# A change to a kernel

A Trainium2 kernel in raw Bass. Each change is traced through the code before it is run; then its result is given, and at the end why.

## The inputs

From the reference program:

~~~python
kernel_name = 'mk_adj_ffn_d1_adj_r2_e8e964'
~~~

The reference program's inputs, by name, type and shape:

~~~text
x: float32 [32, 256, 128]
adj: float32 [32, 256, 256]
nodemask: float32 [32, 256]
L0_gnn_W: float32 [128, 128]
L0_gnn_b: float32 [128]
L0_gnn_a1: float32 [128]
L0_gnn_a2: float32 [128]
L0_gnn_att_b: float32 []
L0_ffn_gate_w: float32 [128, 16]
L0_ffn_gate_b: float32 [16]
L0_ffn_w1: float32 [16, 128, 256]
L0_ffn_b1: float32 [16, 256]
L0_ffn_w2: float32 [16, 256, 128]
L0_ffn_b2: float32 [16, 128]
L0_ffn_gamma: float32 [128]
L0_ffn_beta: float32 [128]
~~~

## The kernel

This version passes the check below. Parts that the changes do not touch are left out, as marked.

~~~python
from contextlib import ExitStack
import concourse.bass as bass
from concourse import mybir
F32 = mybir.dt.float32
BF16 = mybir.dt.bfloat16
I32 = mybir.dt.int32
U32 = mybir.dt.uint32
ALU = mybir.AluOpType
ACT = mybir.ActivationFunctionType
AX = mybir.AxisListType.X
P = 128
D = 128
GRAPHS, NODES = 32, 256
TPG = NODES // P
PAIRS = GRAPHS // 2
RSQRT_BITS = 0x5F3759DF
TPP = 2 * TPG
TILES = GRAPHS * TPG
TOKENS = GRAPHS * NODES
XCHUNKS = ((0, 4), (4, 16), (16, 32), (32, 48), (48, 64))
TPX = max(hi - lo for lo, hi in XCHUNKS)
EXPERTS, HID, TOPK = 16, 256, 2
assert EXPERTS == PAIRS
FC = HID // P
BT = 256
TPB = BT // P
IN_RING = 8
RING = 4
NBLK = -(-(TOKENS * TOPK // BT + EXPERTS) // IN_RING) * IN_RING
BTURNS = NBLK // IN_RING
CAP = TOKENS + BT
PAD_ROW = EXPERTS * CAP
TO, WEIGHT, FIRST = D, D + 1, D + 2
RW = D + 3
B1, B2, W2 = HID, HID + FC, HID + FC + D
WCOLS = W2 + FC * D
HA = D + 2
GT = 4
GROUPS = TILES // GT
CRING = 4
CTURNS = GROUPS // CRING
DVE_FROM = 3
LOOP_FROM, LOOP_TO = 4, PAIRS - 2
SCATTERS = TPP * TOPK
EPS = 1e-5
def begun(turn, ago=1):
    return not isinstance(turn, int) or turn >= ago
def valid(pair):
    return not isinstance(pair, int) or 0 <= pair < PAIRS
def build(nc, x, adj, nodemask, gnn_w, gnn_b, gnn_a1, gnn_a2, att_b, gate_w, gate_b, experts, gamma, beta, out):
    ctx = ExitStack()
    with ctx:
        def sb(name, shape, dt=F32):
            return ctx.enter_context(nc.sbuf_tensor(name, shape, dt))
        def sem(name):
            return ctx.enter_context(nc.semaphore(name))
        sorted_x = nc.dram_tensor("sorted_x", (PAD_ROW + BT, RW), F32, kind="Internal").ap()
        token_y = nc.dram_tensor("token_y", (TOKENS * TOPK, D), F32, kind="Internal").ap()
        ident = sb("ident", [P, P])
        before = sb("before", [P, P], BF16)
        ones = sb("ones", [P, P], BF16)
        ones_f = sb("ones_f", [P, P])
# ... lines 63 to 67 left out
        neg_half = sb("neg_half", [P, TPX])
        eps_t = sb("eps_t", [P, 1])
        w_raw = sb("w_raw", [D, D])
        mask_rows = sb("mask_rows", [TILES, P])
        vec = sb("vec", [P, 4])
        a1_bc = sb("a1_bc", [P, P])
        w_aug = sb("w_aug", [P, HA])
        u1_bc = sb("u1_bc", [P, P])
        h_bias = sb("h_bias", [1, HA])
        att_b_sb = sb("att_b_sb", [1, 1])
        gate_w_sb = sb("gate_w_sb", [D, EXPERTS])
        gate_b_bc = sb("gate_b_bc", [P, EXPERTS])
        gamma_bc = sb("gamma_bc", [P, D])
        beta_bc = sb("beta_bc", [P, D])
        mask_t = sb("mask_t", [P, TILES])
        mask_sq = sb("mask_sq", [P, TILES])
        xmid = sb("xmid", [P, TILES, D])
# ... lines 85 to 91 left out
        xnT = sb("xnT", [P, TPP * P])
# ... lines 93 to 96 left out
        st2 = sb("st2", [P, TPP, 6])
        mv2 = sb("mv2", [P, TPP, 2])
        rs2 = sb("rs2", [P, 2, TPP])
        var_eps = sb("var_eps", [P, 2, TPP])
        bits = sb("bits", [P, 2, TPP], I32)
        newton = sb("newton", [P, 4, TPP])
        lead = sb("lead", [P, TPP])
        xrow = sb("xrow", [P, 2, TOPK, TPP, RW])
        xn2 = sb("xn2", [P, TPP, D])
        xn2T = sb("xn2T", [P, TPP * P])
        logits = sb("logits", [P, TPP, EXPERTS])
        m8 = sb("m8", [P, TPP, 8])
        i8 = sb("i8", [P, TPP, 8], U32)
        onehot = sb("onehot", [P, TPP, TOPK, EXPERTS])
# ... lines 111 to 137 left out
        psum = ctx.enter_context(nc.psum_tensor("psum", [P, 8, 512], F32))
        xT_ps, adjT_ps, h_ps, s1_ps, agg_ps, route_ps = (
            psum[:, 0, :], psum[:, 1:3, :], psum[:, 3, :], psum[:, 4, :], psum[:, 5:7, :], psum[:, 7, :])
        agg_v = agg_ps[:, :, 0:TPG * (D + 1)].rearrange("p g (t c) -> p g t c", c=D + 1)
        h_v = h_ps[:, 0:TPG * HA].rearrange("p (t c) -> p t c", c=HA)
        gate_v = route_ps[:, 0:TPP * EXPERTS].rearrange("p (t e) -> p t e", e=EXPERTS)
        rank_v = route_ps[:, TPP * EXPERTS:2 * TPP * EXPERTS].rearrange("p (t e) -> p t e", e=EXPERTS)
        total_v = route_ps[:, 2 * TPP * EXPERTS:(2 * TPP + 1) * EXPERTS]
        weights_in, consts_in, late_in, w2_in = (
            sem("weights_in"), sem("consts_in"), sem("late_in"), sem("w2_in"))
        const_done = sem("const_done")
        pool_step, dve_step = sem("pool_step"), sem("dve_step")
        setup_pe, setup_dve = sem("setup_pe"), sem("setup_dve")
        x_in = [sem(f"x_in{c}") for c in range(len(XCHUNKS))]
        adj_in_s = [sem(f"adj_in{p}") for p in range(2)]
        stats1, rstd1_done, xn_done = sem("stats1"), sem("rstd1_done"), sem("xn_done")
        xT_done, xT_copied = sem("xT_done"), sem("xT_copied")
# ... lines 155 to 159 left out
        x2T_done, x2T_copied, gate_done = sem("x2T_done"), sem("x2T_copied"), sem("gate_done")
# ... lines 161 to 175 left out
        def free_after(i, slot):
            return 16 * SCATTERS * ((i - slot) // 2)
        x_v = x.rearrange("g (t p) c -> p (g t) c", p=P)
        out_v = out.rearrange("g (t p) c -> p (g t) c", p=P)
        adj_v = adj.rearrange("g (t p) n -> g p t n", p=P)
        token_v = token_y.rearrange("(t p k) c -> p t k c", p=P, k=TOPK)
        block = ctx.enter_context(nc.Block())
        @block.sync
        def _(sp):
            for dst, src in ((w_raw[:, :], gnn_w), (vec[:, 0:1], gnn_a1.rearrange("(p a) -> p a", a=1)),
                             (vec[:, 1:2], gnn_a2.rearrange("(p a) -> p a", a=1)),
                             (vec[:, 2:3], gnn_b.rearrange("(p a) -> p a", a=1)),
                             (h_bias[:, 0:D], gnn_b.rearrange("(a c) -> a c", a=1)),
                             (att_b_sb[:, :], att_b.rearrange("(a c) -> a c", a=1))):
                sp.dma_start(dst, src).then_inc(weights_in, 16)
            sp.dma_start(mask_rows[:, :], nodemask.rearrange("g (t p) -> (g t) p", p=P)).then_inc(consts_in, 16)
            def load_adj(i):
                for p in range(2):
                    if begun(i):
                        sp.wait_ge(adjT_g, 2 * i + p - 1)
                    sp.dma_start(adj_in[:, p, :, :], adj_v[2 * i + p, :, :, :]).then_inc(adj_in_s[p], 16)
            def load_w2(e):
                sp.dma_start(w2[:, bass.ds(e, 1), :], experts[bass.ds(e, 1), :, W2:WCOLS].rearrange("a p c -> p a c")
                             ).then_inc(w2_in, 16)
            load_adj(0)
            for dst, src in ((gate_w_sb[:, :], gate_w), (gate_b_bc[:, :], gate_b.partition_broadcast(P)),
                             (gamma_bc[:, :], gamma.partition_broadcast(P)),
                             (beta_bc[:, :], beta.partition_broadcast(P))):
                sp.dma_start(dst, src).then_inc(late_in, 16)
            load_w2(0)
            with sp.Fori(1, PAIRS) as i:
                load_adj(i)
                load_w2(i)
            sp.dma_start(sorted_x[PAD_ROW:PAD_ROW + BT, :].rearrange("(p t) c -> p t c", t=TPB),
                         pad_rows[:, :, :]).then_inc(filled, 16)
            sp.wait_ge(fill_done, 1)
            for e in range(0, EXPERTS, 2):
                row = sp.value_load(fill_row[0:1, e:e + 1], min_val=0, max_val=PAD_ROW - BT)
                sp.dma_start(sorted_x[bass.ds(row, BT), :].rearrange("(p t) c -> p t c", t=TPB),
                             pad_rows[:, :, :]).then_inc(filled, 16)
            sp.wait_ge(table_done, 1)
            def load_block(k, q):
                b = k * IN_RING + q
# ... lines 219 to 237 left out
            for q in range(RING):
                sp.wait_ge(yb_out[q], 16 * TPB * NBLK // RING)
            def load_group(k, q):
                g = k * CRING + q
                if begun(k):
                    sp.wait_ge(added, g - CRING + 1)
                sp.dma_start(got[:, q, :, :, :], token_v[:, bass.ds(g * GT, GT), :, :]).then_inc(got_in[q], 16)
            for q in range(CRING):
                load_group(0, q)
# ... lines 247 to 249 left out
            for q in range(CRING):
                sp.wait_ge(res_out[q], 16 * CTURNS)
        @block.gpsimd
        def _(pool):
            g = nc.gpsimd
            g.memset(ident[:, :], 0.0).then_inc(pool_step, 1)
            g.memset(before[:, :], 1.0).then_inc(pool_step, 1)
            g.memset(pad_rows[:, :, :], 0.0).then_inc(pool_step, 1)
            g.memset(ones[:, :], 1.0).then_inc(const_done, 1)
            g.memset(ones_f[:, :], 1.0).then_inc(const_done, 1)
            g.memset(neg_half[:, :], -0.5).then_inc(const_done, 1)
            g.memset(eps_t[:, :], EPS).then_inc(const_done, 1)
            for k in range(TOPK):
                g.memset(xrow[:, :, k, :, FIRST], 1.0 - k).then_inc(const_done, 1)
            pool.wait_ge(pool_step, 3)
            g.affine_select(out=ident[:, :], in_=ident[:, :], compare_op=ALU.not_equal, fill=1.0, base=0,
                            pattern=[[-1, P]], channel_multiplier=1).then_inc(const_done, 1)
            g.affine_select(out=before[:, :], in_=before[:, :], compare_op=ALU.is_gt, fill=0.0, base=0,
                            pattern=[[1, P]], channel_multiplier=-1).then_inc(const_done, 1)
            for dst, pattern, base, by_partition in (
                    (iota_e[:, :], [[1, EXPERTS]], 0, 0), (iota_p[:, :], [[0, 1]], 0, 1),
                    (first_row[:, :], [[CAP, EXPERTS]], 0, 0), (result_row[:, :, :], [[1, TOPK], [2 * P, TILES]], 0, 2),
                    (pad_rows[:, :, TO], [[2, TPB]], 2 * TOKENS, 2 * TPB)):
                g.iota(dst, pattern=pattern, base=base, channel_multiplier=by_partition,
                       allow_small_or_imprecise_dtypes=True).then_inc(const_done, 1)
            def rstd1_of(c):
                lo, hi = XCHUNKS[c]
                pool.wait_ge(stats1, c + 1)
                g.tensor_scalar(rs1[:, lo:hi], mv1[:, lo:hi, 1], EPS, None, ALU.add).then_inc(pool_step, 1)
                g.tensor_scalar(shift1[:, 0, lo:hi], mv1[:, lo:hi, 0], -1.0, None, ALU.mult).then_inc(pool_step, 1)
                pool.wait_ge(pool_step, 3 + 3 * c + 2)
# ... lines 281 to 284 left out
            def scatter(slot):
                for t in range(TPP):
                    for k in range(TOPK):
                        pool.indirect_dma_start(
                            sorted_x, bass.IndirectOffsetOnAxis(ap=rows[:, slot, t, k:k + 1], axis=0),
                            xrow[:, slot, k, t, :], None).then_inc(scattered[slot], 16)
            def turn(i, slot):
                pool.wait_ge(xrow_done, i + 1)
                pool.wait_ge(rows_done, i + 1)
                pool.sem_inc(pool_passed, 1)
                scatter(slot)
# ... lines 296 to 308 left out
            def finish(k, q):
                i = k * CRING + q
                pool.wait_ge(z_done, i + 1)
                g.tensor_tensor(z[:, q, :, :], z[:, q, :, :], gamma_bc[:, None, :].broadcast_to([P, GT, D]), ALU.mult
                                ).then_inc(scaled, 1)
                if begun(k):
                    pool.wait_ge(res_out[q], 16 * k)
                pool.wait_ge(scaled, i + 1)
                g.tensor_tensor(res[:, q, 0:DVE_FROM, :], z[:, q, 0:DVE_FROM, :], xmid[:, bass.ds(i * GT, DVE_FROM), :],
                                ALU.add).then_inc(res_done, 1)
            for q in range(CRING):
                finish(0, q)
            with pool.Fori(1, CTURNS) as k:
                for q in range(CRING):
                    finish(k, q)
        @block.scalar
        def _(act):
            def load_x(c):
                lo, hi = XCHUNKS[c]
                act.dma_start(xmid[:, lo:hi, :], x_v[:, lo:hi, :]).then_inc(x_in[c], 16)
            load_x(0)
            act.wait_ge(weights_in, 16 * 6)
            load_x(1)
            def norm1(i):
                act.wait_ge(rstd1_done, i + 1)
                if begun(i):
                    act.wait_ge(xT_done, i)
                for t in range(TPP):
                    tile = bass.ds(i * TPP + t, 1)
                    last = act.activation(xn[:, t, :], xmid[:, tile, :].rearrange("p a c -> p (a c)"), ACT.Identity,
                                          bias=shift1[:, 1, tile], scale=rstd1[:, tile])
                last.then_inc(xn_done, 1)
            def transposed2(i):
                act.wait_ge(x2T_done, i + 1)
                if begun(i):
                    act.wait_ge(gate_done, i)
                act.copy(xn2T[:, :], xT_ps).then_inc(x2T_copied, 1)
            def keep(i, slot):
                if begun(i, 2):
                    act.wait_ge(scattered[slot], free_after(i, slot))
                act.copy(xrow[:, slot, :, :, TO], result_row[:, :, bass.ds(i * TPP, TPP)])
                act.copy(xrow[:, slot, :, :, 0:D], xn2[:, None, :, :].broadcast_to([P, TOPK, TPP, D])).then_inc(x_kept, 1)
            def weigh(i, slot):
                act.wait_ge(chosen_done, i + 1)
                for k in range(TOPK):
                    last = act.activation(xrow[:, slot, k, :, WEIGHT], lead[:, :], ACT.Sigmoid, scale=1.0 - 2.0 * k)
                last.then_inc(xrow_done, 1)
            def transposed(i):
                act.wait_ge(xT_done, i + 1)
                if begun(i):
                    act.wait_ge(h_g, 2 * i)
                act.copy(xnT[:, :], xT_ps).then_inc(xT_copied, 1)
            def keep_h(i, p, slot):
                act.wait_ge(h_g, 2 * i + p + 1)
                if begun(i, 2):
                    act.wait_ge(agg_g, 2 * i + p - 3)
                act.copy(h_sb[:, slot, p, :, :], h_v).then_inc(h_sb_g, 1)
            def sigmoids(i, slot):
                act.wait_ge(s1_done, i + 1)
# ... lines 368 to 375 left out
            def norm2(i):
                act.wait_ge(rstd2_done, i + 1)
                if begun(i):
                    act.wait_ge(x2T_done, i)
                    act.wait_ge(x_kept, i)
                for t in range(TPP):
                    last = act.activation(xn2[:, t, :], xmid[:, bass.ds(i * TPP + t, 1), :].rearrange("p a c -> p (a c)"),
                                          ACT.Identity, bias=rs2[:, 1, t:t + 1], scale=rs2[:, 0, t:t + 1])
                last.then_inc(xn2_done, 1)
            def turn(m, slot):
                if valid(m + 1):
                    keep_h(m + 1, 0, 1 - slot)
                if valid(m - 2):
                    transposed2(m - 2)
                if valid(m + 2):
                    norm1(m + 2)
                if valid(m + 1):
                    keep_h(m + 1, 1, 1 - slot)
                    sigmoids(m + 1, 1 - slot)
                if valid(m + 2):
                    transposed(m + 2)
                if valid(m - 2):
                    keep(m - 2, slot)
                if valid(m - 1):
                    norm2(m - 1)
                if valid(m - 2):
                    weigh(m - 2, slot)
            act.wait_ge(const_done, 13)
            norm1(0)
            for c in range(2, len(XCHUNKS)):
                load_x(c)
            transposed(0)
            for m in range(-1, LOOP_FROM):
                turn(m, m % 2)
# ... lines 410 to 439 left out
            def deviation(k, q):
                act.wait_ge(y_done, k * CRING + q + 1)
                act.activation(rs3[:, q, 0, :], mv3[:, q, :, 1], ACT.Sqrt, bias=eps_t[:, :]).then_inc(std_done, 1)
# ... lines 443 to 452 left out
            def store_group(k, q):
                g = k * CRING + q
                act.wait_ge(res_done, g + 1)
                act.wait_ge(dve_added, g + 1)
                act.dma_start(out_v[:, bass.ds(g * GT, GT), :], res[:, q, :, :]).then_inc(res_out[q], 16)
# ... lines 458 to 472 left out
        def _(dve):
            v = nc.vector
            steps = [0]
            def step(instruction):
                instruction.then_inc(dve_step, 1)
                steps[0] = steps[0] + 1
                return steps[0]
            def setup():
                dve.wait_ge(weights_in, 16 * 6)
                v.tensor_copy(a1_bc[:, :], vec[:, 0:1].broadcast_to([P, P])).then_inc(setup_dve, 1)
                v.tensor_tensor(vec[:, 3:4], vec[:, 0:1], vec[:, 1:2], ALU.add).then_inc(setup_dve, 1)
                v.memset(h_bias[:, D:D + 1], 1.0).then_inc(setup_dve, 1)
                v.memset(w_aug[:, D:D + 1], 0.0).then_inc(setup_dve, 1)
                dve.wait_ge(const_done, 13)
                step(v.tensor_copy(count[:, :], first_row[:, :]))
                dve.wait_ge(setup_pe, 1)
                n = step(v.tensor_copy(mask_t[:, :], psum[:, 1, 0:TILES]))
                v.tensor_copy(w_aug[:, 0:D], psum[:, 0, 0:P]).then_inc(setup_dve, 1)
                v.tensor_copy(w_aug[:, D + 1:D + 2], psum[:, 0, P:P + 1]).then_inc(setup_dve, 1)
                v.tensor_copy(u1_bc[:, :], psum[:, 0, 2 * P:3 * P]).then_inc(setup_dve, 1)
                v.tensor_tensor(h_bias[:, D + 1:D + 2], psum[0:1, 0, P + 1:P + 2], att_b_sb[:, :], ALU.add
                                ).then_inc(setup_dve, 1)
                dve.wait_ge(dve_step, n)
                step(v.tensor_tensor(mask_sq[:, :], mask_t[:, :], mask_t[:, :], ALU.mult))
            def stats_of(c):
                lo, hi = XCHUNKS[c]
                dve.wait_ge(x_in[c], 16)
                if c:
                    dve.wait_ge(stats1, c)
                for t in range(lo, hi):
                    n = step(v.bn_stats(st1[:, t - lo, :], xmid[:, t, :]))
                dve.wait_ge(dve_step, n)
                for t in range(lo, hi):
                    last = v.bn_aggr(mv1[:, t, :], st1[:, t - lo, :])
                last.then_inc(stats1, 1)
            def attend(i, p, t):
                if t == 0:
                    dve.wait_ge(adjT_g, 2 * i + p + 1)
                    dve.wait_ge(sig_g, 2 * i + p + 1)
                last = v.scalar_tensor_tensor(
                    out=att[:, p, t, :], in0=adjT_ps[:, p, t * NODES:(t + 1) * NODES],
                    scalar=mask_t[:, bass.ds((2 * i + p) * TPG + t, 1)], in1=sig[:, p, t, :], op0=ALU.mult, op1=ALU.mult)
                if t == TPG - 1:
                    last.then_inc(att_g, 1)
            def by_graph(cols, i):
                return cols[:, bass.ds(i * TPP, TPP)].rearrange("p (g t) -> p g t", t=TPG)
            def row_numbers(i):
                dve.wait_ge(rank_done, i + 1)
                return step(v.tensor_tensor(row_of[:, :, :], rank_v, count[:, None, :].broadcast_to([P, TPP, EXPERTS]),
                                            ALU.add))
            def pick(n):
                dve.wait_ge(dve_step, n)
                v.tensor_tensor(count[:, :], count[:, :], total_v, ALU.add).then_inc(ranks_used, 1)
                return step(v.tensor_tensor(picked[:, :, :, :], onehot[:, :, :, :],
                                            row_of[:, :, None, :].broadcast_to([P, TPP, TOPK, EXPERTS]), ALU.mult))
            def place(i, slot, n):
                if begun(i, 2):
                    dve.wait_ge(scattered[slot], free_after(i, slot))
                dve.wait_ge(dve_step, n)
                with nc.allow_low_precision(reason="whole numbers below 2**24 are summed in float32, then stored as int32"):
                    v.tensor_reduce(rows[:, slot, :, :], picked[:, :, :, :], axis=AX, op=ALU.add).then_inc(rows_done, 1)
            def residual_and_place(m, slot):
                i, res, put, now = m - 1, valid(m - 1), valid(m - 3), valid(m)
                if res:
                    dve.wait_ge(agg_g, 2 * i + 2)
                    n = step(v.tensor_tensor(den[:, 0, :, :], agg_v[:, :, :, D], by_graph(mask_t, i), ALU.mult))
                if res:
                    dve.wait_ge(dve_step, n)
                    n = step(v.tensor_scalar(den[:, 1, :, :], den[:, 0, :, :], 1e-8, None, ALU.add))
                if res:
                    dve.wait_ge(dve_step, n)
                    n = step(v.reciprocal(den[:, 2, :, :], den[:, 1, :, :]))
                if now:
                    attend(m, 0, 0)
                if res:
                    dve.wait_ge(dve_step, n)
                    n = step(v.tensor_tensor(den[:, 3, :, :], den[:, 2, :, :], by_graph(mask_sq, i), ALU.mult))
                if put:
                    r = row_numbers(m - 3)
                if res:
                    dve.wait_ge(dve_step, n)
                    for t in range(TPP):
                        row = xmid[:, bass.ds(i * TPP + t, 1), :].rearrange("p a c -> p (a c)")
                        ins = v.scalar_tensor_tensor(out=row, in0=agg_v[:, t // TPG, t % TPG, 0:D],
                                                     scalar=den[:, 3, t // TPG, t % TPG:t % TPG + 1],
                                                     in1=row, op0=ALU.mult, op1=ALU.add)
                    ins.then_inc(xmid_done, 1)
                if put:
                    r = pick(r)
                if now:
                    attend(m, 0, 1)
                if put:
                    place(m - 3, slot, r)
            def variance_and_attention(m):
                i, var, now, n = m - 1, valid(m - 1), valid(m), None
                if var:
                    dve.wait_ge(xmid_done, i + 1)
                    dve.sem_inc(dve_passed, 1)
                    for t in range(TPP):
                        n = step(v.bn_stats(st2[:, t, :], xmid[:, bass.ds(i * TPP + t, 1), :].rearrange("p a c -> p (a c)")))
                if now:
                    attend(m, 1, 0)
                if var:
                    dve.wait_ge(dve_step, n)
                    dve.sem_inc(dve_passed, 1)
                    for t in range(TPP):
                        n = step(v.bn_aggr(mv2[:, t, :], st2[:, t, :]))
                if now:
                    attend(m, 1, 1)
                if var:
                    dve.wait_ge(dve_step, n)
                    n = step(v.tensor_scalar(var_eps[:, 0, :], mv2[:, :, 1], EPS, None, ALU.add))
                    step(v.tensor_scalar(var_eps[:, 1, :], mv2[:, :, 1], EPS, -0.5, ALU.add, ALU.mult))
                return n
            def half_bits(n):
                dve.wait_ge(dve_step, n)
                return step(v.tensor_scalar(bits[:, 0, :], var_eps[:, 0, :].bitcast(I32), 1, None, ALU.arith_shift_right))
            def first_guess(n):
                dve.wait_ge(dve_step, n)
                return step(v.tensor_scalar(bits[:, 1, :], bits[:, 0, :], -1.0, float(RSQRT_BITS), ALU.mult, ALU.add))
            guesses = [bits[:, 1, :].bitcast(F32), newton[:, 2, :], newton[:, 3, :], rs2[:, 0, :]]
            def square(k, n):
                dve.wait_ge(dve_step, n)
                return step(v.tensor_tensor(newton[:, 0, :], guesses[k], guesses[k], ALU.mult))
            def times_variance(n):
                dve.wait_ge(dve_step, n)
                return step(v.tensor_tensor(newton[:, 1, :], newton[:, 0, :], var_eps[:, 1, :], ALU.mult))
            def better_guess(k, n):
                dve.wait_ge(dve_step, n)
                return step(v.scalar_tensor_tensor(out=guesses[k + 1], in0=newton[:, 1, :], scalar=1.5, in1=guesses[k],
                                                   op0=ALU.add, op1=ALU.mult))
            def shift2(n):
                dve.wait_ge(dve_step, n)
                v.scalar_tensor_tensor(out=rs2[:, 1, :], in0=mv2[:, :, 0], scalar=-1.0, in1=rs2[:, 0, :],
                                       op0=ALU.mult, op1=ALU.mult).then_inc(rstd2_done, 1)
            def gate_logits(i):
                dve.wait_ge(gate_done, i + 1)
                n = step(v.tensor_tensor(logits[:, :, :], gate_v, gate_b_bc[:, None, :].broadcast_to([P, TPP, EXPERTS]),
                                         ALU.add))
                return n
            def largest(n):
                dve.wait_ge(dve_step, n)
                dve.sem_inc(dve_passed, 1)
                for t in range(TPP):
                    n = step(v.max(m8[:, t, :], logits[:, t, :]))
                return n
            def which(i, n):
                dve.wait_ge(dve_step, n)
                dve.sem_inc(dve_passed, 1)
                for t in range(TPP):
                    n = step(v.max_index(i8[:, t, :], m8[:, t, :], logits[:, t, :]))
                if begun(i):
                    dve.wait_ge(xrow_done, i)
                v.tensor_tensor(lead[:, :], m8[:, :, 0], m8[:, :, 1], ALU.subtract)
                return n
            def one_hot(n):
                dve.wait_ge(dve_step, n)
                return step(v.tensor_tensor(
                    onehot[:, :, :, :],
                    i8[:, :, 0:TOPK].rearrange("p t (k a) -> p t k a", a=1).broadcast_to([P, TPP, TOPK, EXPERTS]),
                    iota_e[:, None, None, :].broadcast_to([P, TPP, TOPK, EXPERTS]), ALU.is_equal))
            def choose(n):
                dve.wait_ge(dve_step, n)
                v.tensor_tensor(chosen[:, :, :], onehot[:, :, 0, :], onehot[:, :, 1, :], ALU.add).then_inc(chosen_done, 1)
            def norm_and_route(m, r):
                var, now = valid(m - 1), valid(m - 2)
                if var:
                    r = half_bits(r)
                if now:
                    n = gate_logits(m - 2)
                if var:
                    r = first_guess(r)
                if now:
                    n = largest(n)
                if var:
                    r = square(0, r)
                if now:
                    n = which(m - 2, n)
                if var:
                    r = times_variance(r)
                    r = better_guess(0, r)
                if now:
                    n = one_hot(n)
                if var:
                    r = square(1, r)
                    r = times_variance(r)
                if now:
                    choose(n)
                if var:
                    r = better_guess(1, r)
                    r = square(2, r)
                    r = times_variance(r)
                    r = better_guess(2, r)
                    shift2(r)
            def turn(m, slot):
                residual_and_place(m, 1 - slot)
                norm_and_route(m, variance_and_attention(m))
            stats_of(0)
            setup()
            for c in range(1, len(XCHUNKS) - 1):
                stats_of(c)
            turn(0, 0)
            stats_of(len(XCHUNKS) - 1)
            turn(1, 1)
            turn(2, 0)
            per = steps[0]
            turn(3, 1)
            per = steps[0] - per
            base = steps[0]
# ... lines 682 to 722 left out
            def block_x(k, q):
                b, h = k * IN_RING + q, q % RING
                dve.wait_ge(xbT_ps_done, b + 1)
                if begun(k) or q >= RING:
                    dve.wait_ge(l1_done, b - RING + 1)
                v.tensor_copy(xbT[:, h, :], psum[:, q % 2, 0:BT]).then_inc(xbT_done, 1)
# ... lines 729 to 744 left out
            def add_beta(k):
                tiles = xmid[:, bass.ds(k * GT, GT), :]
                v.tensor_tensor(tiles, tiles, beta_bc[:, None, :].broadcast_to([P, GT, D]), ALU.add)
            base = steps[0]
            def turn_b(k, q):
                block_x(k, q)
                b = k * IN_RING + q - 2
                steps[0] = base + b
                block_y(b, (q - 2) % IN_RING, k * (IN_RING // RING) + (q - 2) // RING)
# ... lines 754 to 768 left out
            def add(k, q):
                dve.wait_ge(got_in[q], 16 * (k + 1))
                if begun(k):
                    dve.wait_ge(z_done, k * CRING + q - CRING + 1)
                v.tensor_tensor(y[:, q, :, :], got[:, q, :, 0, :], got[:, q, :, 1, :], ALU.add).then_inc(added, 1)
            def aggregate(q):
                for t in range(GT):
                    last = v.bn_aggr(mv3[:, q, t, :], st3[:, q, t, :])
                last.then_inc(y_done, 1)
            def stats(k, q):
                dve.wait_ge(added, k * CRING + q + 1)
                dve.sem_inc(dve_passed, 1)
                for t in range(GT):
                    step(v.bn_stats(st3[:, q, t, :], y[:, q, t, :]))
# ... lines 783 to 788 left out
            def finish(k, q):
                g = k * CRING + q
                dve.wait_ge(scaled, g + 1)
                if begun(k):
                    dve.wait_ge(res_out[q], 16 * k)
                v.tensor_tensor(res[:, q, DVE_FROM:GT, :], z[:, q, DVE_FROM:GT, :],
                                xmid[:, bass.ds(g * GT + DVE_FROM, GT - DVE_FROM), :], ALU.add).then_inc(dve_added, 1)
# ... lines 796 to 824 left out
        @block.tensor
        def _(pe):
            mm, tr = nc.tensor.matmul, nc.tensor.transpose
            pe.wait_ge(const_done, 13)
            pe.wait_ge(setup_dve, 4)
            tr(psum[:, 0, 0:P], w_raw[:, :], ident[:, :])
            mm(psum[:, 0, P:P + 1], w_raw[:, :], vec[:, 1:2], start=True, stop=True)
            mm(psum[0:1, 0, P + 1:P + 2], vec[:, 2:3], vec[:, 3:4], start=True, stop=True)
            mm(psum[:, 0, 2 * P:3 * P], w_raw[:, :], a1_bc[:, :], start=True, stop=True)
            pe.wait_ge(consts_in, 16)
            tr(psum[:, 1, 0:TILES], mask_rows[:, :], ident[0:TILES, 0:TILES]).then_inc(setup_pe, 1)
            pe.wait_ge(setup_dve, 8)
            def transpose_x(i):
                pe.wait_ge(xn_done, i + 1)
                if begun(i, 4):
                    pe.wait_ge(x2T_copied, i - 3)
                for t in range(TPP):
                    last = tr(xT_ps[:, t * P:(t + 1) * P], xn[:, t, :], ident[:, :])
                last.then_inc(xT_done, 1)
            def transpose_adj(i):
                for p in range(2):
                    pe.wait_ge(adj_in_s[p], 16 * (i + 1))
                    if begun(i):
                        pe.wait_ge(att_g, 2 * i + p - 1)
                    for jt in range(TPG):
                        for it in range(TPG):
                            last = tr(adjT_ps[:, p, jt * NODES + it * P:jt * NODES + (it + 1) * P],
                                      adj_in[:, p, it, jt * P:(jt + 1) * P], ident[:, :])
                    last.then_inc(adjT_g, 1)
            def project(i, p):
                if p == 0:
                    pe.wait_ge(xT_copied, i + 1)
                if begun(i) or p:
                    pe.wait_ge(h_sb_g, 2 * i + p)
                for t in range(TPG):
                    c = (p * TPG + t) * P
                    mm(h_v[:, t, :], xnT[:, c:c + P], w_aug[:, :], start=True, stop=False)
                    last = mm(h_v[:, t, :], ones_f[0:1, :], h_bias[:, :], start=False, stop=True)
                last.then_inc(h_g, 1)
            def project_s1(i):
                if begun(i):
                    pe.wait_ge(sig_g, 2 * i)
                mm(s1_ps, u1_bc[:, :], xnT[:, :], start=True, stop=True).then_inc(s1_done, 1)
            def aggregate(i, slot):
                if begun(i):
                    pe.wait_ge(xmid_done, i)
                for p in range(2):
                    pe.wait_ge(h_sb_g, 2 * i + p + 1)
                    pe.wait_ge(att_g, 2 * i + p + 1)
                    for it in range(TPG):
                        for jt in range(TPG):
                            last = mm(agg_v[:, p, it, :], att[:, p, jt, it * P:(it + 1) * P], h_sb[:, slot, p, jt, 0:D + 1],
                                      start=(jt == 0), stop=(jt == TPG - 1))
                    last.then_inc(agg_g, 1)
            def transpose_x2(i, fronts):
                pe.wait_ge(xn2_done, i + 1)
                pe.wait_ge(xT_copied, fronts)
                for t in range(TPP):
                    last = tr(xT_ps[:, t * P:(t + 1) * P], xn2[:, t, :], ident[:, :])
                last.then_inc(x2T_done, 1)
            def gate(i):
                if not begun(i):
                    pe.wait_ge(late_in, 16 * 4)
                pe.wait_ge(x2T_copied, i + 1)
                if begun(i):
                    pe.wait_ge(ranks_used, i)
                for t in range(TPP):
                    last = mm(gate_v[:, t, :], xn2T[:, t * P:(t + 1) * P], gate_w_sb[:, :], start=True, stop=True)
                last.then_inc(gate_done, 1)
            def rank(i):
                pe.wait_ge(chosen_done, i + 1)
                for t in range(TPP):
                    for s in range(t):
                        mm(rank_v[:, t, :], ones[:, :], chosen[:, s, :], start=(s == 0), stop=False)
                    mm(rank_v[:, t, :], before[:, :], chosen[:, t, :], start=(t == 0), stop=True)
                for t in range(TPP):
                    last = mm(total_v, ones[:, :], chosen[:, t, :], start=(t == 0), stop=(t == TPP - 1))
                last.then_inc(rank_done, 1)
            def turn(m, slot):
                if valid(m + 1):
                    project(m + 1, 0)
                if valid(m):
                    transpose_adj(m)
                if valid(m - 3):
                    rank(m - 3)
                if valid(m - 2):
                    transpose_x2(m - 2, m + 2 if not isinstance(m, int) else min(m + 2, PAIRS))
                if valid(m + 1):
                    project_s1(m + 1)
                    project(m + 1, 1)
                if valid(m - 2):
                    gate(m - 2)
                if valid(m + 2):
                    transpose_x(m + 2)
                if valid(m):
                    aggregate(m, slot)
            transpose_x(0)
            for m in range(-1, LOOP_FROM):
                turn(m, m % 2)
            with pe.Fori(0, (LOOP_TO - LOOP_FROM) // 2) as j:
                for s in range(2):
# ... lines 926 to 928 left out
            pe.wait_ge(table_cols, 1)
            mm(psum[0:1, 0, 0:P], blk[:, 7:8], ident[:, :], start=True, stop=True).then_inc(table_ps, 1)
            pe.wait_ge(table_done, 1)
            def turn_x(k, q, early):
# ... lines 933 to 955 left out
            def expert_of(b):
                entry = pe.value_load(tab[0:1, bass.ds(b, 1)], min_val=0, max_val=PAD_ROW * EXPERTS + EXPERTS - 1)
                return bass.ds((entry & (EXPERTS - 1)).with_bounds(min_val=0, max_val=EXPERTS - 1), 1)
# ... lines 959 to 975 left out
def kernel(x, adj, nodemask, L0_gnn_W, L0_gnn_b, L0_gnn_a1, L0_gnn_a2, L0_gnn_att_b, L0_ffn_gate_w, L0_ffn_gate_b,
# ... lines 977 to 994 left out
    args = [nc.dram_tensor(name, a.shape, F32, kind="ExternalInput").ap() for name, a in arrays.items()]
    out = nc.dram_tensor("out_dram", (GRAPHS, NODES, D), F32, kind="ExternalOutput").ap()
# ... lines 997 to 999 left out
~~~

## The check

Each version is built for the chip and then run in the instruction-level simulator with its race detector on. The run must end, and the outputs must be finite and agree with the reference within bounds. A version can fail by a data race, a semaphore race, a deadlock, NaN or inf, wrong values, a read of memory that it has not written, or a refusal by the build. The simulator fills memory that was never written with NaN and refuses most reads of bytes that still belong to an earlier tile.

## Change 1, to the kernel above

~~~diff
--- before.py
+++ after.py
@@ -14,10 +14,12 @@
 TPG = NODES // P
 PAIRS = GRAPHS // 2
 RSQRT_BITS = 0x5F3759DF
+GUESS_BITS = RSQRT_BITS - (1 << 30) - (1 << 22)
 TPP = 2 * TPG
 TILES = GRAPHS * TPG
 TOKENS = GRAPHS * NODES
-XCHUNKS = ((0, 4), (4, 16), (16, 32), (32, 48), (48, 64))
+XCHUNKS = ((0, 4), (4, 8)) + tuple((lo, lo + 8) for lo in range(8, TILES, 8))
+EARLY_X = 3
 TPX = max(hi - lo for lo, hi in XCHUNKS)
 EXPERTS, HID, TOPK = 16, 256, 2
 assert EXPERTS == PAIRS
@@ -56,7 +58,8 @@
             return ctx.enter_context(nc.semaphore(name))
         sorted_x = nc.dram_tensor("sorted_x", (PAD_ROW + BT, RW), F32, kind="Internal").ap()
         token_y = nc.dram_tensor("token_y", (TOKENS * TOPK, D), F32, kind="Internal").ap()
-        ident = sb("ident", [P, P])
+        ident_aug = sb("ident_aug", [P, HA])
+        ident = ident_aug[:, 0:P]
         before = sb("before", [P, P], BF16)
         ones = sb("ones", [P, P], BF16)
         ones_f = sb("ones_f", [P, P])
@@ -68,6 +71,9 @@
         neg_half = sb("neg_half", [P, TPX])
         eps_t = sb("eps_t", [P, 1])
         w_raw = sb("w_raw", [D, D])
+        w_less = sb("w_less", [D, D])
+        e_last = sb("e_last", [1, P])
+        warm = sb("warm", [P, 1])
         mask_rows = sb("mask_rows", [TILES, P])
         vec = sb("vec", [P, 4])
         a1_bc = sb("a1_bc", [P, P])
@@ -77,6 +83,8 @@
         att_b_sb = sb("att_b_sb", [1, 1])
         gate_w_sb = sb("gate_w_sb", [D, EXPERTS])
         gate_b_bc = sb("gate_b_bc", [P, EXPERTS])
+        gate_last = sb("gate_last", [P, EXPERTS])
+        gate_aug = sb("gate_aug", [P, 2, EXPERTS])
         gamma_bc = sb("gamma_bc", [P, D])
         beta_bc = sb("beta_bc", [P, D])
         mask_t = sb("mask_t", [P, TILES])
@@ -97,14 +105,13 @@
         st2 = sb("st2", [P, TPP, 6])
         mv2 = sb("mv2", [P, TPP, 2])
         rs2 = sb("rs2", [P, 2, TPP])
-        var_eps = sb("var_eps", [P, 2, TPP])
+        var_eps = sb("var_eps", [P, TPP])
         bits = sb("bits", [P, 2, TPP], I32)
         newton = sb("newton", [P, 4, TPP])
         lead = sb("lead", [P, TPP])
         xrow = sb("xrow", [P, 2, TOPK, TPP, RW])
         xn2 = sb("xn2", [P, TPP, D])
         xn2T = sb("xn2T", [P, TPP * P])
-        logits = sb("logits", [P, TPP, EXPERTS])
         m8 = sb("m8", [P, TPP, 8])
         i8 = sb("i8", [P, TPP, 8], U32)
         onehot = sb("onehot", [P, TPP, TOPK, EXPERTS])
@@ -145,7 +152,7 @@
         total_v = route_ps[:, 2 * TPP * EXPERTS:(2 * TPP + 1) * EXPERTS]
         weights_in, consts_in, late_in, w2_in = (
             sem("weights_in"), sem("consts_in"), sem("late_in"), sem("w2_in"))
-        const_done = sem("const_done")
+        const_done, gate_ready = sem("const_done"), sem("gate_ready")
         pool_step, dve_step = sem("pool_step"), sem("dve_step")
         setup_pe, setup_dve = sem("setup_pe"), sem("setup_dve")
         x_in = [sem(f"x_in{c}") for c in range(len(XCHUNKS))]
@@ -180,6 +187,9 @@
         adj_v = adj.rearrange("g (t p) n -> g p t n", p=P)
         token_v = token_y.rearrange("(t p k) c -> p t k c", p=P, k=TOPK)
         block = ctx.enter_context(nc.Block())
+        def load_x(engine, c):
+            lo, hi = XCHUNKS[c]
+            engine.dma_start(xmid[:, lo:hi, :], x_v[:, lo:hi, :]).then_inc(x_in[c], 16)
         @block.sync
         def _(sp):
             for dst, src in ((w_raw[:, :], gnn_w), (vec[:, 0:1], gnn_a1.rearrange("(p a) -> p a", a=1)),
@@ -198,10 +208,13 @@
                 sp.dma_start(w2[:, bass.ds(e, 1), :], experts[bass.ds(e, 1), :, W2:WCOLS].rearrange("a p c -> p a c")
                              ).then_inc(w2_in, 16)
             load_adj(0)
-            for dst, src in ((gate_w_sb[:, :], gate_w), (gate_b_bc[:, :], gate_b.partition_broadcast(P)),
+            for dst, src in ((gate_w_sb[:, :], gate_w), (gate_last[:, :], gate_w[D - 1, :].partition_broadcast(P)),
+                             (gate_b_bc[:, :], gate_b.partition_broadcast(P)),
                              (gamma_bc[:, :], gamma.partition_broadcast(P)),
                              (beta_bc[:, :], beta.partition_broadcast(P))):
                 sp.dma_start(dst, src).then_inc(late_in, 16)
+            for c in range(EARLY_X, len(XCHUNKS)):
+                load_x(sp, c)
             load_w2(0)
             with sp.Fori(1, PAIRS) as i:
                 load_adj(i)
@@ -252,13 +265,15 @@
         @block.gpsimd
         def _(pool):
             g = nc.gpsimd
-            g.memset(ident[:, :], 0.0).then_inc(pool_step, 1)
+            g.memset(ident_aug[:, :], 0.0).then_inc(pool_step, 1)
             g.memset(before[:, :], 1.0).then_inc(pool_step, 1)
             g.memset(pad_rows[:, :, :], 0.0).then_inc(pool_step, 1)
             g.memset(ones[:, :], 1.0).then_inc(const_done, 1)
             g.memset(ones_f[:, :], 1.0).then_inc(const_done, 1)
             g.memset(neg_half[:, :], -0.5).then_inc(const_done, 1)
             g.memset(eps_t[:, :], EPS).then_inc(const_done, 1)
+            g.memset(xnT[:, :], 1.0).then_inc(const_done, 1)
+            g.memset(xn2T[:, :], 1.0).then_inc(const_done, 1)
             for k in range(TOPK):
                 g.memset(xrow[:, :, k, :, FIRST], 1.0 - k).then_inc(const_done, 1)
             pool.wait_ge(pool_step, 3)
@@ -323,12 +338,8 @@
                     finish(k, q)
         @block.scalar
         def _(act):
-            def load_x(c):
-                lo, hi = XCHUNKS[c]
-                act.dma_start(xmid[:, lo:hi, :], x_v[:, lo:hi, :]).then_inc(x_in[c], 16)
-            load_x(0)
-            act.wait_ge(weights_in, 16 * 6)
-            load_x(1)
+            for c in range(EARLY_X):
+                load_x(act, c)
             def norm1(i):
                 act.wait_ge(rstd1_done, i + 1)
                 if begun(i):
@@ -342,7 +353,7 @@
                 act.wait_ge(x2T_done, i + 1)
                 if begun(i):
                     act.wait_ge(gate_done, i)
-                act.copy(xn2T[:, :], xT_ps).then_inc(x2T_copied, 1)
+                act.copy(xn2T[0:D - 1, :], xT_ps[0:D - 1, :]).then_inc(x2T_copied, 1)
             def keep(i, slot):
                 if begun(i, 2):
                     act.wait_ge(scattered[slot], free_after(i, slot))
@@ -357,7 +368,7 @@
                 act.wait_ge(xT_done, i + 1)
                 if begun(i):
                     act.wait_ge(h_g, 2 * i)
-                act.copy(xnT[:, :], xT_ps).then_inc(xT_copied, 1)
+                act.copy(xnT[0:D - 1, :], xT_ps[0:D - 1, :]).then_inc(xT_copied, 1)
             def keep_h(i, p, slot):
                 act.wait_ge(h_g, 2 * i + p + 1)
                 if begun(i, 2):
@@ -400,10 +411,9 @@
                     norm2(m - 1)
                 if valid(m - 2):
                     weigh(m - 2, slot)
-            act.wait_ge(const_done, 13)
+            act.wait_ge(const_done, 15)
+            act.activation(warm[:, :], eps_t[:, :], ACT.Sigmoid)
             norm1(0)
-            for c in range(2, len(XCHUNKS)):
-                load_x(c)
             transposed(0)
             for m in range(-1, LOOP_FROM):
                 turn(m, m % 2)
@@ -477,23 +487,34 @@
                 instruction.then_inc(dve_step, 1)
                 steps[0] = steps[0] + 1
                 return steps[0]
-            def setup():
+            def setup_weights():
                 dve.wait_ge(weights_in, 16 * 6)
                 v.tensor_copy(a1_bc[:, :], vec[:, 0:1].broadcast_to([P, P])).then_inc(setup_dve, 1)
                 v.tensor_tensor(vec[:, 3:4], vec[:, 0:1], vec[:, 1:2], ALU.add).then_inc(setup_dve, 1)
+                v.tensor_scalar(w_less[:, :], w_raw[:, :], w_raw[:, D - 1:D], None, ALU.subtract).then_inc(setup_dve, 1)
                 v.memset(h_bias[:, D:D + 1], 1.0).then_inc(setup_dve, 1)
-                v.memset(w_aug[:, D:D + 1], 0.0).then_inc(setup_dve, 1)
-                dve.wait_ge(const_done, 13)
+                v.memset(e_last[:, 0:P - 1], 0.0).then_inc(setup_dve, 1)
+                v.memset(e_last[:, P - 1:P], 1.0).then_inc(setup_dve, 1)
+                dve.wait_ge(const_done, 15)
+                v.tensor_copy(ident_aug[:, D + 1:D + 2], vec[:, 1:2]).then_inc(setup_dve, 1)
                 step(v.tensor_copy(count[:, :], first_row[:, :]))
+            def setup_projection():
                 dve.wait_ge(setup_pe, 1)
+                v.tensor_tensor(h_bias[:, D + 1:D + 2], psum[0:1, 3, 0:1], att_b_sb[:, :], ALU.add
+                                ).then_inc(setup_dve, 1)
+                dve.wait_ge(setup_pe, 2)
                 n = step(v.tensor_copy(mask_t[:, :], psum[:, 1, 0:TILES]))
-                v.tensor_copy(w_aug[:, 0:D], psum[:, 0, 0:P]).then_inc(setup_dve, 1)
-                v.tensor_copy(w_aug[:, D + 1:D + 2], psum[:, 0, P:P + 1]).then_inc(setup_dve, 1)
-                v.tensor_copy(u1_bc[:, :], psum[:, 0, 2 * P:3 * P]).then_inc(setup_dve, 1)
-                v.tensor_tensor(h_bias[:, D + 1:D + 2], psum[0:1, 0, P + 1:P + 2], att_b_sb[:, :], ALU.add
-                                ).then_inc(setup_dve, 1)
+                v.tensor_copy(u1_bc[:, :], psum[:, 2, 0:P]).then_inc(setup_dve, 1)
+                dve.wait_ge(setup_pe, 3)
+                v.tensor_copy(w_aug[:, :], psum[:, 0, 0:HA]).then_inc(setup_dve, 1)
                 dve.wait_ge(dve_step, n)
                 step(v.tensor_tensor(mask_sq[:, :], mask_t[:, :], mask_t[:, :], ALU.mult))
+            def setup_gate():
+                dve.wait_ge(late_in, 16 * 5)
+                n = step(v.tensor_tensor(gate_aug[:, 0, :], gate_w_sb[:, :], gate_last[:, :], ALU.subtract))
+                dve.wait_ge(dve_step, n)
+                v.scalar_tensor_tensor(out=gate_aug[:, 1, :], in0=gate_b_bc[:, :], scalar=ident[:, D - 1:D],
+                                       in1=gate_aug[:, 0, :], op0=ALU.mult, op1=ALU.add).then_inc(gate_ready, 1)
             def stats_of(c):
                 lo, hi = XCHUNKS[c]
                 dve.wait_ge(x_in[c], 16)
@@ -581,22 +602,21 @@
                     attend(m, 1, 1)
                 if var:
                     dve.wait_ge(dve_step, n)
-                    n = step(v.tensor_scalar(var_eps[:, 0, :], mv2[:, :, 1], EPS, None, ALU.add))
-                    step(v.tensor_scalar(var_eps[:, 1, :], mv2[:, :, 1], EPS, -0.5, ALU.add, ALU.mult))
+                    n = step(v.tensor_scalar(var_eps[:, :], mv2[:, :, 1], EPS, -0.5, ALU.add, ALU.mult))
                 return n
             def half_bits(n):
                 dve.wait_ge(dve_step, n)
-                return step(v.tensor_scalar(bits[:, 0, :], var_eps[:, 0, :].bitcast(I32), 1, None, ALU.arith_shift_right))
+                return step(v.tensor_scalar(bits[:, 0, :], var_eps[:, :].bitcast(I32), 1, None, ALU.arith_shift_right))
             def first_guess(n):
                 dve.wait_ge(dve_step, n)
-                return step(v.tensor_scalar(bits[:, 1, :], bits[:, 0, :], -1.0, float(RSQRT_BITS), ALU.mult, ALU.add))
+                return step(v.tensor_scalar(bits[:, 1, :], bits[:, 0, :], -1.0, float(GUESS_BITS), ALU.mult, ALU.add))
             guesses = [bits[:, 1, :].bitcast(F32), newton[:, 2, :], newton[:, 3, :], rs2[:, 0, :]]
             def square(k, n):
                 dve.wait_ge(dve_step, n)
                 return step(v.tensor_tensor(newton[:, 0, :], guesses[k], guesses[k], ALU.mult))
             def times_variance(n):
                 dve.wait_ge(dve_step, n)
-                return step(v.tensor_tensor(newton[:, 1, :], newton[:, 0, :], var_eps[:, 1, :], ALU.mult))
+                return step(v.tensor_tensor(newton[:, 1, :], newton[:, 0, :], var_eps[:, :], ALU.mult))
             def better_guess(k, n):
                 dve.wait_ge(dve_step, n)
                 return step(v.scalar_tensor_tensor(out=guesses[k + 1], in0=newton[:, 1, :], scalar=1.5, in1=guesses[k],
@@ -605,22 +625,17 @@
                 dve.wait_ge(dve_step, n)
                 v.scalar_tensor_tensor(out=rs2[:, 1, :], in0=mv2[:, :, 0], scalar=-1.0, in1=rs2[:, 0, :],
                                        op0=ALU.mult, op1=ALU.mult).then_inc(rstd2_done, 1)
-            def gate_logits(i):
+            def largest(i):
                 dve.wait_ge(gate_done, i + 1)
-                n = step(v.tensor_tensor(logits[:, :, :], gate_v, gate_b_bc[:, None, :].broadcast_to([P, TPP, EXPERTS]),
-                                         ALU.add))
-                return n
-            def largest(n):
-                dve.wait_ge(dve_step, n)
                 dve.sem_inc(dve_passed, 1)
                 for t in range(TPP):
-                    n = step(v.max(m8[:, t, :], logits[:, t, :]))
+                    n = step(v.max(m8[:, t, :], gate_v[:, t, :]))
                 return n
             def which(i, n):
                 dve.wait_ge(dve_step, n)
                 dve.sem_inc(dve_passed, 1)
                 for t in range(TPP):
-                    n = step(v.max_index(i8[:, t, :], m8[:, t, :], logits[:, t, :]))
+                    n = step(v.max_index(i8[:, t, :], m8[:, t, :], gate_v[:, t, :]))
                 if begun(i):
                     dve.wait_ge(xrow_done, i)
                 v.tensor_tensor(lead[:, :], m8[:, :, 0], m8[:, :, 1], ALU.subtract)
@@ -638,12 +653,10 @@
                 var, now = valid(m - 1), valid(m - 2)
                 if var:
                     r = half_bits(r)
-                if now:
-                    n = gate_logits(m - 2)
                 if var:
                     r = first_guess(r)
                 if now:
-                    n = largest(n)
+                    n = largest(m - 2)
                 if var:
                     r = square(0, r)
                 if now:
@@ -668,13 +681,20 @@
                 residual_and_place(m, 1 - slot)
                 norm_and_route(m, variance_and_attention(m))
             stats_of(0)
-            setup()
-            for c in range(1, len(XCHUNKS) - 1):
+            setup_weights()
+            stats_of(1)
+            setup_projection()
+            for c in (2, 3):
                 stats_of(c)
+            setup_gate()
+            stats_of(4)
             turn(0, 0)
-            stats_of(len(XCHUNKS) - 1)
+            for c in (5, 6):
+                stats_of(c)
             turn(1, 1)
+            stats_of(7)
             turn(2, 0)
+            stats_of(8)
             per = steps[0]
             turn(3, 1)
             per = steps[0] - per
@@ -825,15 +845,16 @@
         @block.tensor
         def _(pe):
             mm, tr = nc.tensor.matmul, nc.tensor.transpose
-            pe.wait_ge(const_done, 13)
-            pe.wait_ge(setup_dve, 4)
-            tr(psum[:, 0, 0:P], w_raw[:, :], ident[:, :])
-            mm(psum[:, 0, P:P + 1], w_raw[:, :], vec[:, 1:2], start=True, stop=True)
-            mm(psum[0:1, 0, P + 1:P + 2], vec[:, 2:3], vec[:, 3:4], start=True, stop=True)
-            mm(psum[:, 0, 2 * P:3 * P], w_raw[:, :], a1_bc[:, :], start=True, stop=True)
+            pe.wait_ge(const_done, 15)
+            pe.wait_ge(setup_dve, 7)
+            mm(psum[0:1, 3, 0:1], vec[:, 2:3], vec[:, 3:4], start=True, stop=True).then_inc(setup_pe, 1)
+            mm(psum[:, 2, 0:P], w_less[:, :], a1_bc[:, :], start=True, stop=True)
             pe.wait_ge(consts_in, 16)
             tr(psum[:, 1, 0:TILES], mask_rows[:, :], ident[0:TILES, 0:TILES]).then_inc(setup_pe, 1)
+            mm(psum[:, 0, 0:HA], w_less[:, :], ident_aug[:, :], start=True, stop=False)
             pe.wait_ge(setup_dve, 8)
+            mm(psum[:, 0, 0:HA], e_last[:, :], h_bias[:, :], start=False, stop=True).then_inc(setup_pe, 1)
+            pe.wait_ge(setup_dve, 10)
             def transpose_x(i):
                 pe.wait_ge(xn_done, i + 1)
                 if begun(i, 4):
@@ -858,8 +879,7 @@
                     pe.wait_ge(h_sb_g, 2 * i + p)
                 for t in range(TPG):
                     c = (p * TPG + t) * P
-                    mm(h_v[:, t, :], xnT[:, c:c + P], w_aug[:, :], start=True, stop=False)
-                    last = mm(h_v[:, t, :], ones_f[0:1, :], h_bias[:, :], start=False, stop=True)
+                    last = mm(h_v[:, t, :], xnT[:, c:c + P], w_aug[:, :], start=True, stop=True)
                 last.then_inc(h_g, 1)
             def project_s1(i):
                 if begun(i):
@@ -884,12 +904,12 @@
                 last.then_inc(x2T_done, 1)
             def gate(i):
                 if not begun(i):
-                    pe.wait_ge(late_in, 16 * 4)
+                    pe.wait_ge(gate_ready, 1)
                 pe.wait_ge(x2T_copied, i + 1)
                 if begun(i):
                     pe.wait_ge(ranks_used, i)
                 for t in range(TPP):
-                    last = mm(gate_v[:, t, :], xn2T[:, t * P:(t + 1) * P], gate_w_sb[:, :], start=True, stop=True)
+                    last = mm(gate_v[:, t, :], xn2T[:, t * P:(t + 1) * P], gate_aug[:, 1, :], start=True, stop=True)
                 last.then_inc(gate_done, 1)
             def rank(i):
                 pe.wait_ge(chosen_done, i + 1)
@@ -903,7 +923,7 @@
             def turn(m, slot):
                 if valid(m + 1):
                     project(m + 1, 0)
-                if valid(m):
+                if valid(m) and begun(m):
                     transpose_adj(m)
                 if valid(m - 3):
                     rank(m - 3)
@@ -919,6 +939,7 @@
                 if valid(m):
                     aggregate(m, slot)
             transpose_x(0)
+            transpose_adj(0)
             for m in range(-1, LOOP_FROM):
                 turn(m, m % 2)
             with pe.Fori(0, (LOOP_TO - LOOP_FROM) // 2) as j:
~~~

### Trace

1. Hunks in order.
- Constants: `GUESS_BITS`; `XCHUNKS` becomes nine chunks (0,4),(4,8),(8,16)…(56,64); `EARLY_X = 3`.
- Buffers: `ident` becomes a view of `ident_aug` [P,130]; new `w_less`, `e_last`, `warm`, `gate_last`, `gate_aug`; `var_eps` one row; `logits` gone; semaphore `gate_ready`.
- SP: five `late_in` DMAs; chunks 3 to 8.
- Pool: memsets of `ident_aug`, `xnT`, `xn2T`.
- ACT: chunks 0 to 2; copies of partitions 0:127 only; `const_done` 15; `warm` sigmoid.
- DVE: setup split in three, PSUM banks 0 to 3; Newton seed; `max`/`max_index` read `gate_v`; new `stats_of` order.
- PE: new setup, single-matmul `project`, `gate_aug`, `transpose_adj(0)` hoisted.

2. `const_done`: 4 memsets, 2 new ones, 2 `xrow`, 2 `affine_select`, 5 iotas make 15, matching all three printed waits. `late_in` is 5×16.

3. `setup_dve`. `setup_weights` increments: `a1_bc` 1, `vec[:,3]` 2, `w_less` 3, `h_bias` D 4, `e_last` 5 and 6, `ident_aug` column 7. `setup_projection`: `h_bias` D+1 8, `u1_bc` 9, `w_aug` 10. One in-order engine increments. PE waits 7 before reading `w_less`, `a1_bc`, `ident_aug`; 8 before the `e_last` matmul, which needs `setup_pe` 1 from the first matmul, so no cycle; 10 before bank 0 is reused by `transpose_x(0)`. The `ident_aug` column write follows `const_done` 15, whose `affine_select` followed `pool_step` 3, so the memset is behind it.

4. Setup banks. DVE reads bank 3 after `setup_pe` 1 while PE writes banks 2, 1, 0. Banks 1 and 2 are read after `setup_pe` 2, bank 0 after 3. The Trainium skill, "PSUM — Partial Sum Buffer", states that matmuls complete in program order, so 2 covers the bank 2 matmul. The bank 0 group has no other start between its two matmuls. `transpose_adj(0)` overwrites banks 1 and 2 after `setup_dve` 10: `u1_bc` is 9, and the `mask_t` copy precedes it on DVE.

5. Algebra. Normalised rows sum to zero, so x127 = −Σ others. `w_less[o,c] = W[o,c] − W[o,127]`; `w_less.T @ ident_aug` gives row 127 zero, column D zero, column D+1 the a2 projection. `e_last` adds `h_bias` to row 127, where `xnT` holds 1.0. Correct. For s1, `u1_bc` row 127 is zero, and b·a1 stays in `vec[:,3]`. `gate_aug[:,1]` is the bias at partition 127 plus differences. This needs `xn2` without an affine step, and `norm2` applies only scale and shift. The residual sum of the rows is rounding-sized.

6. Newton seed. For v' = −v/2 the bits are bits(v) − 2^23 + sign bit, as a signed value bits(v) − 2^23 − 2^31. The arithmetic shift gives bits(v)/2 − 2^22 − 2^30. Negating and adding `RSQRT − 2^30 − 2^22` yields `RSQRT − bits(v)/2`. Same seed; float rounding of about 64 units is harmless.

7. Chunks against pairs. Does `act.wait_ge(rstd1_done, i + 1)` still count pairs? In the passing code five chunks serve sixteen pairs, so the left-out part of `rstd1_of` increments by more than one per chunk or otherwise by pair; those lines and the Pool call order are left out. `pool_step` at `3 + 3 * c + 2` is generic in c. New chunks cover pair 0, pair 1, then two pairs each. `TPX` is 8.

8. DVE order against need. `stats_of(0..4)` covers tiles 0 to 31, pairs 0 to 7, before `turn(0)`. Chunk 8 is done after `turn(2)`. ACT `norm1(m+2)` needs pair 8 only at m=6. Pool may wait on `stats1` for chunks 5 to 8 before scattering. DVE `place(i)` first waits `scattered` at i=2, m=5; ACT `keep(2)` at m=4. DVE turns 0 to 2 need `xrow_done` only with i≥1 (m=3). All `stats_of` precede. SP issues chunks 3 to 8 after `load_adj(0)`, which has no wait at i=0. No cycle. `per` is measured around `turn(3,1)` alone.

9. The removed `gate_logits` took the gate reads; now `max` and `max_index` read bank 7. Writers of bank 7: `gate(i)` waits `ranks_used` i; `rank(i)` waits `chosen_done` i+1. `choose` follows `one_hot`, which waited `dve_step` n for `max_index(i)`. So `rank(i)` is behind all gate reads of i. `gate(i+1)` waits `ranks_used` i+1, from `pick` in DVE turn i+3, later still; `pick`'s `total_v` read carries the increment, and `row_numbers` was waited. `largest(i)` waits `gate_done` i+1. Closed. `max_index` takes `m8` from SBUF and one PSUM input, which that PSUM page allows.

10. `xnT` write-after-read: `transposed(i)` waits `h_g` 2i, from `project(i-1,1)`, issued after `project_s1(i-1)`. Unchanged. The first copy follows `const_done` 15 on ACT, so the Pool memset of `xnT` and `xn2T` precedes it. A 127-partition copy starts at partition 0, legal. The bank 0 reuse waits are unchanged. Are `xnT`/`xn2T` reused later? No printed line does.

11. Bank 3 reuse: `project(0,0)` writes `h_v` after `setup_dve` 10, beyond the read at 8. `h_v` tiles are two single start/stop matmuls in disjoint columns, 260 ≤ 512; clearing bits leaves data.

12. Same-engine neighbours on DVE. `w_less` reads `w_raw` only, after `weights_in` 96. `e_last` memsets are disjoint. `h_bias` columns D and D+1 are disjoint from the DMA's 0:D. `count` is written with `step`, later waits cover it. `setup_gate` waits n between its two ops, and `ident` is covered by `const_done`. `gamma_bc`, `beta_bc`: previously PE's `late_in` wait; now DVE waits 80 itself and Pool and ACT inherit through later semaphores. `w_aug`'s column D memset is replaced by the full copy, all 130 columns written by the first matmul.

13. ACT removed `weights_in` wait: it only paced a DMA. `warm` reads `eps_t` after `const_done`, and nothing reads `warm`. `transpose_adj(0)` hoisted waits only `adj_in_s` 16; `begun(0)` is false, so turn 0 skips it, and a loop register is always begun. `adjT_g` counts stay 2 per pair. `stats_of(1)` before `setup_projection` reuses `st1` behind `stats1` 1.

14. Weighing. No printed line shows a race, miscount or cycle. The riskiest new access is DVE reading `gate_v` in bank 7 directly, closed by `pe.wait_ge(chosen_done, i + 1)` and `pe.wait_ge(ranks_used, i)`. Residual doubt lies in the unseen `rstd1_of` lines and top-2 ties under changed rounding. The forecast is a pass.

Verdict before the run: it passes the check (chance of passing: 77 in 100).

### Result

The version passed the check. It also gave the right result on a Trainium2 chip.

## Why change 1 passed

A near version failed with a data race:

~~~text
PsumBankConflict: PSUM bank conflict (core 0): DVE READ(psum) and the earlier PE WRITE(psum) both use PSUM bank 1, partitions 0-31, and nothing orders them: the earlier instruction is PE instruction #3 and engine DVE is only synchronized with PE instructions through #1.
Prior Instruction I-3785 :  PE Matmult wait:S[consts_in]>=16 out=[dt.float32@psum_set+512:[[4096, 128], [1, 64]]] in=[dt.float32@ident_aug_set:[[130, 64], [1, 64]], dt.float32@mask_rows_set:[[128, 64], [1, 128]]] start_tensor_calc=True stop_tensor_calc=True is_transpose=True tile_size=(64, 128) tile_position=(0, 0)  update:S[setup_pe]++1
[cut]
~~~

From that version to this one:

~~~diff
--- before.py
+++ after.py
@@ -501,5 +501,5 @@
             def setup_projection():
                 dve.wait_ge(setup_pe, 1)
-                v.tensor_tensor(h_bias[:, D + 1:D + 2], psum[0:1, 1, 2 * P:2 * P + 1], att_b_sb[:, :], ALU.add
+                v.tensor_tensor(h_bias[:, D + 1:D + 2], psum[0:1, 3, 0:1], att_b_sb[:, :], ALU.add
                                 ).then_inc(setup_dve, 1)
                 dve.wait_ge(setup_pe, 2)
@@ -848,5 +848,5 @@
             pe.wait_ge(const_done, 15)
             pe.wait_ge(setup_dve, 7)
-            mm(psum[0:1, 1, 2 * P:2 * P + 1], vec[:, 2:3], vec[:, 3:4], start=True, stop=True).then_inc(setup_pe, 1)
+            mm(psum[0:1, 3, 0:1], vec[:, 2:3], vec[:, 3:4], start=True, stop=True).then_inc(setup_pe, 1)
             mm(psum[:, 2, 0:P], w_less[:, :], a1_bc[:, :], start=True, stop=True)
             pe.wait_ge(consts_in, 16)
~~~

The setup was easiest to break where DVE reads PSUM while PE is still issuing. After `dve.wait_ge(setup_pe, 1)`, DVE reads the b·(a1+a2) scalar, ordered only behind the first matmul. PE goes on to write banks 2, 1 and 0 with no wait on that read until `pe.wait_ge(setup_dve, 8)`. Both lines use `psum[0:1, 3, 0:1]`, and bank 3 has no other writer until `project`, behind `pe.wait_ge(setup_dve, 10)`.

The near version kept the scalar at `psum[0:1, 1, 2 * P:2 * P + 1]`. The message names DVE's read against PE instruction #3, the `mask_rows` transpose into bank 1, partitions 0-31, with DVE synchronized only through #1. The columns are disjoint: 256 against 0 to 63.

The deciding rule is in the Trainium skill, "PSUM — Partial Sum Buffer": two engines on one bank and quadrant at once collide even at different addresses, so the guard goes by bank and quadrant. The message agrees. An overlap on the chip would raise `PSUM_COLLISION` (not run). The original kernel also read this scalar from a shared bank, 0, protected because its single `setup_pe` increment sat on the last setup instruction.

The trace in hindsight. The forecast was right. Step 4 decided it: DVE reads bank 3 after `setup_pe` 1 while PE writes banks 2, 1, 0; step 11 closed the reuse of bank 3. One clause of step 5 is false as written: `vec[:,3]` holds a1+a2, and b·a1 reaches `h_bias` column D+1 through the first setup matmul; the algebra itself holds. The counts hold: `const_done` 15, `setup_dve` 7, 8, 10, `late_in` 80, 260 columns. Step 14 ranked the bank 7 `gate_v` read as riskiest; the near version broke at the setup bank instead. Steps 7 and 8 rested on the left-out `rstd1_of` lines and Pool call order, and step 12 on unseen waits before `gamma_bc` is read. The simulator and chip runs settle those doubts, and the top-2 ties, for these inputs.

To carry over. When one PE setup semaphore is split into several increments so that DVE can read PSUM early, list for each DVE read the bank and quadrant of every PE write issued after the increment it waits on; disjoint columns in one bank do not separate them.
